# A change to a kernel

A Trainium2 kernel in raw Bass. Each change is traced through the code before it is run; then its result is given, and at the end why.

## The inputs

From the reference program:

~~~python
kernel_name = 'mk_adj_resnorm_d2_adj_r2_f76ee5'
~~~

The reference program's inputs, by name, type and shape:

~~~text
x: float32 [16, 512, 128]
adj: float32 [16, 512, 512]
nodemask: float32 [16, 512]
L0_gnn_weight: float32 [5, 128, 128]
L0_gnn_w_ih: float32 [384, 128]
L0_gnn_w_hh: float32 [384, 128]
L0_gnn_b_ih: float32 [384]
L0_gnn_b_hh: float32 [384]
L1_gnn_W1: float32 [5, 128, 256]
L1_gnn_b1: float32 [5, 256]
L1_gnn_W2: float32 [5, 256, 128]
L1_gnn_b2: float32 [5, 128]
L1_gnn_fusion_w: float32 [5]
~~~

## The kernel

This version passes the check below. Parts that the changes do not touch are left out, as marked.

~~~python
from contextlib import ExitStack
from math import e as EULER
import concourse.bass as bass
from concourse import mybir
ALU = mybir.AluOpType
ACT = mybir.ActivationFunctionType
AX_X = mybir.AxisListType.X
F32 = mybir.dt.float32
F16 = mybir.dt.float16
F8 = mybir.dt.float8e4
U32 = mybir.dt.uint32
P = 128
B, N, D = 16, 512, 128
L = 5
NI = N // P
K = B * L
GROUPS = [list(range(25)), [0, 1, 2, 3, 4, 5, 6, 7, 8], [0, 9, 10, 11, 12, 13, 14],
          [6, 7, 8, 12, 13, 14], [3, 4, 5, 9, 10, 11]]
G = len(GROUPS)
HID = 256
NH = HID // P
Q = 4
S = P // Q
NC = B // Q
EPS = 1e-5
# ... lines 26 to 63 left out
TAIL = NC - 1
SLOT = [Q * sum(len(m) for m in GROUPS[1:g]) for g in range(1, G + 1)]
# ... lines 66 to 74 left out
EARLY = K - 2
assert E0 == Q * TAIL
COLS_OF = [slice(S if t >= K - Q else 0, N) for t in range(K)]
ROWS_OF = [S if max(m) >= S // 2 else S // 2 for m in GROUPS]
# ... lines 79 to 81 left out
COL = [sum(Q * r for r in ROWS_OF[:g]) for g in range(G + 1)]
def batch_stage(k, half):
    for name, at in BATCH_AT.items():
# ... lines 85 to 95 left out
def graph_net_kernel(nc, x, adj, nodemask, weight, w_ih, w_hh, b_ih, b_hh, W1, b1, W2, b2, fusion_w, out):
    ctx = ExitStack()
    with ctx:
# ... lines 99 to 102 left out
        def sem(name):
            return ctx.enter_context(nc.semaphore(name))
# ... lines 105 to 118 left out
        WC = sb("WC", [P, L, 2, 3, D], F16)
# ... lines 120 to 126 left out
        COLS = sb("COLS", [P, rows_1 + G * NH], F32)
# ... lines 128 to 130 left out
        B1 = COLS[:, rows_1:].rearrange("p (g j) -> p g j", g=G)
# ... lines 132 to 134 left out
        MV = sb("MV", [P, 4 + NC, NI, 2], F32)
        VE = sb("VE", [P, 4 + NC, NI + 1], F32)
        RS = sb("RS", [P, 4 + NC, NI + 1], F32)
        NB = sb("NB", [P, 4, NI + 1], F32)
        NHALF = sb("NHALF", [P, G * NC], F32)
# ... lines 140 to 151 left out
        W1S = sb("W1S", [P, G, HID], F32)
        W2S = sb("W2S", [P, G, NH, D], F32)
        B2S = sb("B2S", [P, G, D], F32)
        YT = sb("YT", [P, COL[G]], F32)
        H1 = sb("H1", [P, NH, G, P], F32)
# ... lines 157 to 175 left out
        pZ = pb("pZ", [P, N])
# ... lines 177 to 179 left out
        pC = pb("pC", [P, N])
# ... lines 181 to 189 left out
        AGE = as_flat[:, 7 * D:8 * D].bitcast(F16).rearrange("p (h q n) -> p h q n", h=2, q=Q)
# ... lines 191 to 203 left out
        GM = as_part(848, PACK)
        BR = as_part(976, PACK)
# ... lines 206 to 210 left out
        LAST_BANKS = [pA2[:, 1, :], pC, pA2[:, 0, :], pC, pA2[:, 1, :], pR, pZ]
        LAST_PARTS = [slice(0, 3), slice(3, G)]
# ... lines 213 to 252 left out
        BD_STEPS = 4 + Q
        bd_p = sem("bd_p")
        am_p = sem("am_p")
        zero_p = sem("zero_p")
# ... lines 257 to 266 left out
        z_mm = sem("z_mm")
# ... lines 268 to 285 left out
        f_var = sem("f_var")
        f_rs = sem("f_rs")
        f_nb = sem("f_nb")
        f_sc = sem("f_sc")
        f_x1 = sem("f_x1")
        f_on = sem("f_on")
        f_dn = sem("f_dn")
        f_dv = sem("f_dv")
        c_mm = sem("c_mm")
        c_ea = sem("c_ea")
        g_mm = sem("g_mm")
        g_ea = sem("g_ea")
        g_gp = sem("g_gp")
        g_dv = sem("g_dv")
        g_fu = sem("g_fu")
        g_z = sem("g_z")
        g_rs = sem("g_rs")
        g_zo = sem("g_zo")
# ... lines 304 to 325 left out
        def _(sp):
# ... lines 327 to 331 left out
            def load_a(b):
                sp.dma_start(AS[:, b % 3, :, :], adj[b, :, :].rearrange("(i p) n -> p i n", p=P)).then_inc(ld_a[b % 3], 16)
# ... lines 334 to 356 left out
            def store_y(b):
                sp.wait_ge(f_on, b + 1)
                if E0 <= b < B - 2:
                    sp.wait_ge(f_dn, b - E0 + 1)
                if b >= B - 2:
                    sp.wait_ge(f_dv, b - B + 3)
                sp.dma_start(out[b, S:P, :], Y[S:P, b % 4, 0, :]).then_inc(st_y[b % 4], 16)
                sp.dma_start(out[b, P:N, :].rearrange("(i p) d -> p i d", p=P),
                             Y[:, b % 4, 1:NI, :]).then_inc(st_y[b % 4], 16)
            def store_z(c):
                sp.wait_ge(g_zo, 1)
                sp.dma_start(out[Q * c:Q * c + Q, 0:S, :], FUB[:, c, :]).then_inc(st_z, 16)
# ... lines 369 to 371 left out
            for i in range(NI):
                sp.dma_start(AS[:, 0, i, :], adj[0, i * P:(i + 1) * P, :]).then_inc(ld_a0[i], 16)
            sp.wait_ge(ld_wi, 32)
            load_x(1)
            load_a(1)
            load_x(2)
# ... lines 378 to 384 stand in the diff
                        turn_back(b)
                for b in range(B):
                    if t == FINAL[b] + SCALED[b] + 5:
                        store_y(b)
            for b in range(B - 4):
                if FINAL[b] + SCALED[b] + 5 >= K:
# ... lines 391 to 399 left out
        def _(pool):
# ... lines 401 to 407 left out
            g_.memset(NHALF[:, :], -0.5)
# ... lines 409 to 419 left out
            def first_state(t):
# ... lines 421 to 426 left out
                g_.tensor_tensor(H[:, b, :], HT[:, b, 0, :], HT[:, b, 1, :], ALU.add).then_inc(hm, 1)
            def kept_share(k):
# ... lines 429 to 434 left out
                cs = COLS_OF[k]
                g_.tensor_tensor(ZH[:, cs], Z[:, cs], H[:, b, cs], ALU.mult).then_inc(zh_p, 1)
            def halves(b):
# ... lines 438 to 440 left out
                g_.tensor_tensor(YM[:, :, :], y_halves(b)[:, 0], y_halves(b)[:, 1], ALU.add).then_inc(f_sum, 1)
# ... lines 442 to 445 left out
            def residual(b):
# ... lines 447 to 450 left out
                g_.tensor_tensor(Y[:, b % 4, :, :], YM[:, :, :], XR[:, b % 3, :, :], ALU.add).then_inc(f_y, 1)
            def inverse_root(b):
# ... lines 453 to 455 left out
                if b < E0:
                    pool.wait_ge(f_mv, b + 1)
                    g_.tensor_scalar(VE[:, w, 0:NI], MV[:, w, :, 1], 1.0 + EPS, EPS * EPS, ALU.mult, ALU.add)
                    g_.tensor_scalar(VE[:, w, NI:NI + 1], MV[:, w, 0:1, 1], EPS, None, ALU.add).then_inc(f_sc, 1)
                    pool.wait_ge(f_sc, 3 * b + 1)
                    g_.tensor_tensor(RS[:, w, :], VE[:, w, :], NHALF[:, 0:NI + 1], ALU.pow).then_inc(f_sc, 1)
                    pool.wait_ge(f_sc, 3 * b + 2)
                    g_.tensor_tensor(VE[:, w, 0:NI], MV[:, w, :, 0], RS[:, w, 0:NI], ALU.mult)
                    g_.tensor_tensor(VE[:, w, NI:NI + 1], MV[:, w, 0:1, 0], RS[:, w, NI:NI + 1], ALU.mult).then_inc(f_sc, 1)
                    pool.wait_ge(f_sc, 3 * b + 3)
# ... lines 466 to 472 stand in the diff
            def inverse_roots_batch():
                pool.wait_ge(g_z, 3)
                g_.tensor_tensor(RS[:, 4:4 + TAIL, 0], VE[:, 4:4 + TAIL, 0], NHALF[:, 0:TAIL], ALU.pow).then_inc(g_rs, 1)
            def prepare_batch(k):
                at = [sum(len(m) for m in GROUPS[1:g]) for g in range(1, G + 1)]
                if k == 55:
# ... lines 479 to 485 left out
                elif k == 56:
                    for g in range(1, G):
                        n, j = len(GROUPS[g]), 0
                        dst = SEL[:, SLOT[g - 1]:SLOT[g]].rearrange("p (q j) -> p q j", q=Q)
                        src = IDF[:, :].rearrange("p (q n) -> p q n", q=Q)
# ... lines 491 to 494 left out
                elif k == 58:
                    g_.tensor_copy(BDA[:, :, 0:P].rearrange("p c (q n) -> p c q n", q=Q), BD[:, 0, 0:TAIL, :, :])
                elif 59 <= k < 61:
                    for g in ((1, 2), (3, 4))[k - 59]:
                        j = 0
                        dst = BDA[:, :, P + SLOT[g - 1]:P + SLOT[g]].rearrange("p c (q j) -> p c q j", q=Q)
# ... lines 501 to 503 left out
                    if g == G - 1:
# ... lines 505 to 507 left out
                        g_.tensor_scalar(rows, rows, IDF[:, BIAS_ROW:BIAS_ROW + 1], None, ALU.add).then_inc(g_gp, 1)
                elif k == 57:
                    for g in range(1, G):
                        part = GM[:, SLOT[g - 1]:SLOT[g]]
                        last = g_.affine_select(out=part, in_=part, compare_op=ALU.is_ge, fill=0.0, base=-SLOT[g - 1],
# ... lines 513 to 515 left out
                    for g in range(1, G):
                        part = GM[:, SLOT[g - 1]:SLOT[g]]
                        last = g_.affine_select(out=part, in_=part, compare_op=ALU.is_ge, fill=0.0, base=SLOT[g] - 1,
                                                pattern=[[0, SLOT[g] - SLOT[g - 1]]], channel_multiplier=-1)
                    last.then_inc(g_gp, 1)
                    for g in range(1, G):
                        part = BR[:, SLOT[g - 1]:SLOT[g]]
                        last = g_.affine_select(out=part, in_=part, compare_op=ALU.not_equal, fill=1.0,
# ... lines 524 to 526 left out
            def early_messages(k):
                g_.tensor_copy(HP[:, GRAPH[k] - E0, :], H[:, GRAPH[k], 0:S])
                if k == K - 2:
                    g_.tensor_copy(HP[:, Q - 1, :], H[:, B - 1, 0:S])
                pool.wait_ge(ag_lo, k + 1)
                g_.tensor_copy(AGE[:, :, GRAPH[k] - E0, :], AG[:, k % 2, :, 0:S]).then_inc(e_ag, 1)
            def early_share():
                pool.wait_ge(e_z, 1)
                g_.tensor_tensor(ZHE.rearrange("p (q n) -> p q n", q=Q), ZE.rearrange("p (q n) -> p q n", q=Q),
                                 HP, ALU.mult).then_inc(e_zh, 1)
            def early_root():
                pool.wait_ge(e_var, 3)
                g_.tensor_tensor(RS[:, 4 + TAIL, 1:2], VE[:, 4 + TAIL, 1:2], NHALF[:, 0:1], ALU.pow).then_inc(e_rs, 1)
# ... lines 540 to 551 left out
            def prepare(k):
                if k == 6:
                    pool.wait_ge(fw_x, 1)
                    g_.tensor_tensor(FW[:, :], EC[:, :], FX[:, :], ALU.pow).then_inc(fw_p, 1)
                elif k == 7:
                    pool.wait_ge(wc_mm, L)
                    g_.memset(BD[:, :, :, :, :].rearrange("p g c q s -> p (g c q s)"), 0.0)
                    g_.memset(H1[:, :, :, :].rearrange("p h g n -> p (h g n)"), 0.0).then_inc(zero_p, 1)
                elif 8 <= k < 8 + G:
                    g = k - 8
                    if g == 0:
                        pool.wait_ge(ld_c, 16 * Q)
# ... lines 564 to 577 left out
                elif 24 <= k < 24 + G:
# ... lines 579 to 581 left out
                    g_.tensor_scalar(W2S[:, g, :, :].rearrange("p j e -> p (j e)"),
                                     W2S[:, g, :, :].rearrange("p j e -> p (j e)"),
                                     FW[:, g:g + 1], None, ALU.mult).then_inc(w2_p, 1)
# ... lines 585 to 645 left out
        def _(pe):
            mm = nc.tensor.matmul
            tr = nc.tensor.transpose
            pe.wait_ge(ident, 2)
            for _ in range(WARM_UP):
                mm(pHN[:, 0:P], IDF[:, :], IDF[:, :], start=True, stop=True)
# ... lines 652 to 656 left out
            def merge(l, bank):
                mm(bank[:, 0:3 * D], WLT[:, l, :], WIT, start=True, stop=True).then_inc(wc_mm, 1)
            def aggregate(k):
# ... lines 660 to 666 left out
                for i in range(NI):
# ... lines 668 to 671 left out
                    for h in range(2):
                        last = mm(pA2[:, k % 2, :], NAT[:, k % 2, h, i, :], A8[:, b, i, :],
                                  start=(h == 0 and i == 0), stop=(h == 1 and i == NI - 1))
                last.then_inc(ag_mm, 1)
            def split_product(bank, w_hi, w_lo, v_hi, v_lo, start, stop):
                mm(bank, w_hi, v_hi, start=start, stop=False)
                mm(bank, w_hi, v_lo, start=False, stop=False)
                return mm(bank, w_lo, v_hi, start=False, stop=stop)
            def gates_of_state(k, between=lambda: None):
                b = GRAPH[k]
                cs = COLS_OF[k]
                ht = [HT[:, b, h, cs] for h in range(2)]
# ... lines 684 to 690 left out
                split_product(pHN[:, cs], WH[:, 0, 2, :], WH[:, 1, 2, :], ht[0], ht[1], True, True)
                if k > 0:
                    pe.wait_ge(sig_r, k)
                split_product(pR[:, cs], WH[:, 0, 0, :], WH[:, 1, 0, :], ht[0], ht[1], True, False)
                between()
                if k > 0:
                    pe.wait_ge(sig_z, k)
                split_product(pZ[:, cs], WH[:, 0, 1, :], WH[:, 1, 1, :], ht[0], ht[1], True, False)
            def first_gates_of_state():
# ... lines 700 to 703 left out
                for bank, g in banks:
                    mm(bank[:, :], WH[:, 0, g, :], hi, start=True, stop=False)
                pe.wait_ge(x_lo, 1)
                for bank, g in banks:
                    mm(bank[:, :], WH[:, 0, g, :], lo, start=False, stop=False)
                pe.wait_ge(wh_lo, 1)
                for bank, g in banks:
# ... lines 711 to 717 stand in the diff
                if k == NEW_LAYER[l]:
# ... lines 719 to 729 stand in the diff
                for i in range(NI):
                    for h in range(2):
                        last = mm(AGC, NAT[:, (K - 1) % 2, h, i, :], A8[:, B - 1, i, 0:S],
                                  start=(h == 0 and i == 0), stop=(h == 1 and i == NI - 1))
                last.then_inc(e_ac, 1)
            def early_gates():
                ht = [HT[:, E0:E0 + Q, h, 0:S] for h in range(2)]
                ag = [AGE[:, h, :, :] for h in range(2)]
                wh = [[WH[:, h, g, :] for g in range(3)] for h in range(2)]
                wc = [[WC[:, L - 1, h, g, :] for g in range(3)] for h in range(2)]
                banks = [t.rearrange("p (q n) -> p q n", q=Q) for t in (pRE, pHNE, pZE, pINE)]
                def product(bank, w, g, v, start, stop):
                    mm(bank, w[0][g], v[0], start=start, stop=False)
                    mm(bank, w[0][g], v[1], start=False, stop=False)
                    return mm(bank, w[1][g], v[0], start=False, stop=stop)
                pe.wait_ge(e_ag, Q - 1)
# ... lines 746 to 748 left out
                product(banks[0], wc, 0, ag, False, True)
                product(banks[2], wh, 1, ht, True, False)
                product(banks[2], wc, 1, ag, False, True).then_inc(e_mm, 1)
                product(banks[3], wc, 2, ag, True, True).then_inc(e_mm, 1)
# ... lines 753 to 755 left out
            def back(b):
                pe.wait_ge(h_v, FINAL[b] + 1)
                if b == BY_DMA:
                    pe.wait_ge(g_dv, 1)
                if b == E0:
                    pe.wait_ge(g_fu, 2)
                if b == B - 1:
                    pe.wait_ge(t_v, K)
                elif b > BY_DMA:
                    pe.wait_ge(f_ym, b)
                for i in range(NI):
                    last = tr(BACK_BANKS[b][:, i * P:(i + 1) * P], H[:, b, i * P:(i + 1) * P], IDF[:, :])
                last.then_inc(f_mm, 1)
            def conv_a(c, bank):
                pe.wait_ge(ag_lo, K)
                pe.wait_ge(e_x, 1)
# ... lines 772 to 781 stand in the diff
                    for h in range(NH):
                        last = mm(bank[:, j * P:(j + 1) * P], H1[:, h, g, :], W2S[:, g, h, :],
                                  start=(h == 0), stop=(h == NH - 1))
                    if j == 0:
                        behind_first()
                last.then_inc(c_mm, 1)
            def conv_d(c, groups, bank, biased=False):
                for j, g in enumerate(groups):
                    last = mm(bank[:, j * P:(j + 1) * P], BD[:, g, c, :, :].rearrange("p q n -> p (q n)"), S2[:, g, :],
                              start=not biased, stop=not biased or j == len(groups) - 1)
                last.then_inc(c_mm, 1)
            def conv_sum(groups, bank):
                for g in groups:
                    last = mm(bank, IDF[:, :], H1[:, 0, g, :], start=False, stop=(g == G - 1))
                if g == G - 1:
                    last.then_inc(c_mm, 1)
            def biases(groups, bank):
                pe.wait_ge(b2_v, 1)
                mm(bank, IDF[:, :], B2S[:, groups, :].rearrange("p g e -> p (g e)"), start=True, stop=False)
            wide = [t[:, 0:TAIL * P].rearrange("p (c x) -> p c x", c=TAIL) for t in (pC, pF)]
            short = pF[:, 0:TAIL * PACK].rearrange("p (c x) -> p c x", c=TAIL)
            def batch(stage):
                if stage == "prep":
# ... lines 805 to 808 left out
                    mm(short, SEL, BDA[:, :, P:WIDE], start=True, stop=True).then_inc(g_mm, 1)
                elif stage == "A01":
                    pe.wait_ge(f_x1, 2 * Q)
                    pe.wait_ge(g_ea, BATCH_EA["selt"])
                    pe.wait_ge(g_dv, 1)
                    for c in range(2):
                        last = mm(pC[:, c * WIDE:(c + 1) * WIDE], X1[:, c, :], BDA[:, c, :], start=True, stop=True)
                    last.then_inc(g_mm, 1)
                elif stage == "A2":
                    pe.wait_ge(f_x1, TAIL * Q)
                    pe.wait_ge(g_ea, BATCH_EA["A01"])
                    mm(pC[:, 0:WIDE], X1[:, 2, :], BDA[:, 2, :], start=True, stop=True).then_inc(g_mm, 1)
                elif stage in ("B0", "B1"):
                    h = int(stage[1])
                    pe.wait_ge(g_ea, BATCH_EA["B0a" if h else "A2"])
                    mm(wide[0], W1S[:, 0, h * P:(h + 1) * P], YTB[:, :, 0:P], start=True, stop=True).then_inc(g_mm, 1)
                    if h == 0:
                        pe.wait_ge(f_ym, E0)
                    else:
                        pe.wait_ge(g_ea, BATCH_EA["B0b"])
                    for g in range(1, G):
                        last = mm(packed(short, g), W1S[:, g, h * P:(h + 1) * P], packed(YTB[:, :, P:WIDE], g),
                                  start=True, stop=True)
                    last.then_inc(g_mm, 1)
                elif stage == "S":
                    pe.wait_ge(w2_p, G)
                    pe.wait_ge(g_ea, BATCH_EA["B1a"])
                    for h in range(NH):
                        last = mm(wide[0], W2S[:, 0, h, :], H1B[:, h, :, 0:P], start=(h == 0), stop=(h == NH - 1))
                    last.then_inc(g_mm, 1)
                    pe.wait_ge(g_ea, BATCH_EA["B1b"])
                    for g in range(1, G):
                        for h in range(NH):
# ... lines 842 to 861 left out
                elif stage == "sum":
                    pe.wait_ge(g_ea, BATCH_EA["Db"])
                    mm(pF[:, 0:TAIL * D], SELT, RDB, start=True, stop=True).then_inc(g_mm, 1)
            def between(k):
                if k == 2:
                    pe.wait_ge(ld_wl, 16)
                    pe.wait_ge(cols_v, 1)
                    for l in range(1, L):
                        last = tr(pC[:, (l - 1) * D:l * D], WL[:, l, :], IDF[:, :])
                    last.then_inc(wl_t, 1)
                if 3 <= k < L + 2:
                    l = k - 2
                    if l == 1:
                        pe.wait_ge(wl_v, 1)
                    else:
                        pe.wait_ge(wc_lo, l - 1)
                    merge(l, pF if l % 2 else pC)
# ... lines 879 to 896 left out
            gates_of_messages(0)
            aggregate(1)
            for k in range(1, K):
                if at := batch_stage(k, 0):
                    batch(at)
                for b in range(B):
                    if k == FINAL[b] + 2 and BY_DMA <= b < E0:
                        back(b)
                if k == EARLY:
                    early_gates()
                if k == EARLY + 1:
                    conv_a(TAIL, LAST_BANKS[0])
                if 2 < k < K - 1:
                    aggregate(k + 1)
                gates_of_state(k)
                between(k)
                if at := batch_stage(k, 1):
                    batch(at)
                if k == EARLY - 1:
                    early_aggregate()
                    back(E0)
                if k == EARLY:
                    early_back()
# ... lines 920 to 940 stand in the diff
            pe.wait_ge(c_ea, 5)
            conv_d(TAIL, range(3, G), LAST_BANKS[6], True)
            pe.wait_ge(c_ea, 6)
            conv_sum(range(0, 3), FUT)
            pe.wait_ge(c_ea, 7)
            conv_sum(range(3, G), FUT)
        @block.scalar
        def _(act):
            fn = nc.scalar.activation
# ... lines 950 to 954 left out
            def load_weights(k):
                if k == 3:
                    act.dma_start(FW[:, :], fusion_w.partition_broadcast(P)).then_inc(ld_f, 16)
                if 4 <= k < 4 + Q:
                    q = k - 4
                    act.dma_start(AB[S * q:S * q + S, :, :],
                                  adj.rearrange("(c q) n m -> q n c m", q=Q)[q, 0:S, :, 0:S]).then_inc(ld_c, 16)
# ... lines 962 to 965 left out
                if k == 14:
                    act.dma_start(W1S[:, :, :], W1.rearrange("g d e -> d g e")).then_inc(ld_g, 16)
                if k == 18:
                    act.dma_start(W2S[:, :, :, :], W2.rearrange("g (j h) e -> h g j e", j=NH)).then_inc(ld_g, 16)
                if k == EARLY - 12:
                    act.wait_ge(a_cast, 2 * (B - 1))
                    act.dma_start(XE, x[E0:E0 + Q, 0:S, :]).then_inc(ld_e, 16)
            def load_a(b):
                if b == 3:
                    act.wait_ge(a0_cast, NI)
                else:
                    act.wait_ge(a_cast, 2 * (b - 3))
                act.dma_start(AS[:, b % 3, :, :], adj[b, :, :].rearrange("(i p) n -> p i n", p=P)).then_inc(ld_a[b % 3], 16)
# ... lines 979 to 982 left out
            def natural_hi(t):
# ... lines 984 to 989 left out
                fn(NAT[:, t % 2, 0, :, :], XS[:, b % 3, :, :], ACT.Copy).then_inc(nat_hi, 1)
            def transposed_hi(t, bank):
                act.wait_ge(x_t, t + 1)
                fn(HT[:, t, 0, :], bank[:, :], ACT.Copy).then_inc(x_hi, 1)
            def merged_hi(l, bank):
                act.wait_ge(wc_mm, l + 1)
                fn(WC[:, l, 0, :, :].rearrange("p g d -> p (g d)"), bank[:, 0:3 * D], ACT.Copy,
                   scale=WSCALE).then_inc(wc_hi, 1)
            def aggregated_hi(k):
# ... lines 999 to 1001 left out
                fn(AG[:, k % 2, 0, :], pA2[:, k % 2, :], ACT.Copy).then_inc(ag_hi, 1)
            def state_hi(k):
                act.wait_ge(h_v, k + 1)
                fn(HT[:, GRAPH[k], 0, :], H[:, GRAPH[k], :], ACT.Copy).then_inc(h_hi, 1)
            def reset_gate(k):
# ... lines 1007 to 1009 left out
                cs = COLS_OF[k]
                fn(R[:, cs], pR[:, cs], ACT.Sigmoid, bias=BRZ[:, 0:1], scale=UNSCALE).then_inc(sig_r, 1)
            def update_gate(k):
                act.wait_ge(z_mm, k + 1)
# ... lines 1014 to 1016 left out
                cs = COLS_OF[k]
                fn(Z[:, cs], pZ[:, cs], ACT.Sigmoid, bias=BRZ[:, 1:2], scale=UNSCALE).then_inc(sig_z, 1)
            def new_gate(k):
                act.wait_ge(u_v, k + 1)
                cs = COLS_OF[k]
                fn(pIN[:, cs], T[:, cs], ACT.Tanh, bias=BI[:, 2:3], scale=UNSCALE).then_inc(n_a, 1)
            def masked(b):
                act.wait_ge(f_mm, b - BY_DMA + 1)
                act.wait_ge(f_y, b)
                for i in range(NI):
                    last = fn(YM[:, i, :], BACK_BANKS[b][:, i * P:(i + 1) * P], ACT.Copy, scale=MASK[:, b, i:i + 1])
                last.then_inc(f_ym, 1)
            def early_hi():
                act.wait_ge(e_ac, 1)
                fn(AGE[:, 0, Q - 1, :], AGC, ACT.Copy).then_inc(e_hi, 1)
            def early_gate(out, bank, bias, done):
                act.wait_ge(e_mm, 1)
                fn(out, bank, ACT.Sigmoid, bias=bias, scale=UNSCALE).then_inc(done, 1)
            def early_new():
                act.wait_ge(e_t, 2)
                fn(pINE, TE, ACT.Tanh, bias=BI[:, 2:3], scale=UNSCALE).then_inc(e_n, 1)
            def normalise(b, blocks=range(NI)):
                w = b % 4
                act.wait_ge(f_nb, b + 1)
                if b < E0:
                    n = b % Q
                    fn(X1[S * n:S * n + S, b // Q, :], Y[0:S, w, 0, :], ACT.Identity,
                       bias=NB[0:S, w, NI:NI + 1], scale=RS[0:S, w, NI:NI + 1]).then_inc(f_x1, 1)
                    blocks = list(blocks)[1:] + [0]
                for i in blocks:
                    if b < E0 and i == 0:
                        act.wait_ge(f_x1, b + 1)
                    last = fn(Y[:, w, i, :], Y[:, w, i, :], ACT.Identity,
                              bias=NB[:, w, i:i + 1], scale=RS[:, w, i:i + 1])
                last.then_inc(f_on, 1)
# ... lines 1052 to 1065 stand in the diff
            def batch(stage):
                if stage == "prep":
                    act.wait_ge(g_mm, BATCH_MM["selt"])
                    fn(SELT, pC[:, 0:P], ACT.Copy).then_inc(g_ea, 1)
                elif stage == "A01":
                    act.wait_ge(g_mm, BATCH_MM["A01"])
                    fn(YTB[:, 0:2, :].rearrange("p c x -> p (c x)"), pC[:, 0:2 * WIDE], ACT.Copy).then_inc(g_ea, 1)
                elif stage == "A2":
                    act.wait_ge(g_mm, BATCH_MM["A2"])
                    fn(YTB[:, 2, :], pC[:, 0:WIDE], ACT.Copy).then_inc(g_ea, 1)
                elif stage in ("B0", "B1"):
# ... lines 1077 to 1079 left out
                    fn(H1B[:, h, :, 0:P], wide[0], ACT.Relu, bias=B1[:, 0, h:h + 1]).then_inc(g_ea, 1)
                    act.wait_ge(g_mm, BATCH_MM[stage + "b"])
                    for g in range(1, G):
                        last = fn(packed(H1B[:, h, :, P:WIDE], g), packed(short, g), ACT.Relu, bias=B1[:, g, h:h + 1])
                    last.then_inc(g_ea, 1)
                elif stage == "S":
# ... lines 1086 to 1088 left out
                    fn(STB[:, :, 0:P].rearrange("p c (q n) -> p c q n", q=Q)[:, :, :, 0:n],
                       wide[0].rearrange("p c (q n) -> p c q n", q=Q)[:, :, :, 0:n], ACT.Copy).then_inc(g_ea, 1)
                    act.wait_ge(g_mm, BATCH_MM["Sb"])
                    fn(STB[:, :, P:WIDE], short, ACT.Copy).then_inc(g_ea, 1)
                elif stage == "T":
                    for j, name in enumerate(("Ta", "Tb")):
                        act.wait_ge(g_mm, BATCH_MM[name])
                        fn(S2B[:, :, j, :], wide[j], ACT.Copy).then_inc(g_ea, 1)
                elif stage == "D":
                    act.wait_ge(g_mm, BATCH_MM["Db"])
                    fn(RDB, pF[:, 0:TAIL * D], ACT.Relu).then_inc(g_ea, 1)
# ... lines 1100 to 1106 left out
            fn(FS[:, 3:4], ONE[:, 0:1], ACT.Sigmoid)
# ... lines 1108 to 1110 left out
            fn(WH[:, 0, :, :].rearrange("p g d -> p (g d)"), pA2[:, 1, 0:3 * D], ACT.Copy,
               scale=WSCALE).then_inc(wh_hi, 1)
            act.wait_ge(wi_t, 1)
            fn(WT, pIN[:, :], ACT.Copy).then_inc(wi_v, 1)
            merged_hi(0, pIN)
            natural_hi(1)
            aggregated_hi(0)
            transposed_hi(1, pF)
# ... lines 1119 to 1128 stand in the diff
                if k + 3 < K and LAYER[k + 3] == 0:
                    natural_hi(k + 3)
                load_weights(k)
                for b in range(B):
                    if b >= 4 and k == LOAD_A_AT[b]:
                        load_a(b)
# ... lines 1135 to 1138 left out
                if at := batch_stage(k, 0):
                    batch(at)
                for b in range(B):
                    if k == FINAL[b] + SCALED[b] + 1 and b < E0:
                        normalise(b)
                if SPLIT[k - 1]:
                    state_hi(k - 1)
                if 3 <= k < L + 2:
                    merged_hi(k - 2, pF if (k - 2) % 2 else pC)
                if at := batch_stage(k, 1):
                    batch(at)
                if k == EARLY - 1:
# ... lines 1151 to 1164 stand in the diff
                if k == EARLY - 1:
# ... lines 1166 to 1172 stand in the diff
                act.wait_ge(c_mm, 4 + part)
                n = (groups.stop - groups.start) * D
                fn(S2[:, groups, :].rearrange("p g e -> p (g e)"), LAST_BANKS[3 + part][:, 0:n],
                   ACT.Copy).then_inc(c_ea, 1)
            for part, groups in enumerate(LAST_PARTS):
                act.wait_ge(c_mm, 6 + part)
                n = (groups.stop - groups.start) * D
                fn(H1[:, 0, groups, :].rearrange("p g e -> p (g e)"), LAST_BANKS[5 + part][:, 0:n],
                   ACT.Relu).then_inc(c_ea, 1)
            normalise(B - 2, range(2))
            normalise(B - 1, range(2, NI))
            act.wait_ge(z_o, 1)
            act.dma_start(out[E0:B, 0:S, :], ZO[:, :]).then_inc(st_z, 16)
        @block.vector
        def _(dve):
# ... lines 1188 to 1196 left out
            def split_lo(dst_hi, dst_lo, bank):
                return v.scalar_tensor_tensor(out=dst_lo, in0=bank[:, 0:3 * D].rearrange("p (g d) -> p g d", g=3),
                                              scalar=WSCALE, in1=dst_hi, op0=ALU.mult, op1=ALU.subtract)
# ... lines 1200 to 1206 left out
            def cast_half(b, h):
                dve.wait_ge(ld_a[b % 3], 16 * (b // 3 + (b % 3 > 0)))
                v.tensor_scalar(A8[:, b, 2 * h:2 * h + 2, :].rearrange("p i n -> p (i n)"),
                                AS[:, b % 3, 2 * h:2 * h + 2, :].rearrange("p i n -> p (i n)"), 0.0, None,
                                ALU.not_equal, saturate=False).then_inc(a_cast, 1)
# ... lines 1212 to 1215 left out
            def candidate(k):
                cs = COLS_OF[k]
                dve.wait_ge(sig_r, k + 1)
                v.scalar_tensor_tensor(out=T[:, cs], in0=pHN[:, cs], scalar=BHN[:, 0:1], in1=R[:, cs],
                                       op0=ALU.add, op1=ALU.mult).then_inc(t_v, 1)
                dve.wait_ge(t_v, k + 1)
                dve.wait_ge(in_mm, k + 1)
                v.tensor_tensor(T[:, cs], pIN[:, cs], T[:, cs], ALU.add).then_inc(u_v, 1)
            def new_state(k):
                cs = COLS_OF[k]
                dve.wait_ge(n_a, k + 1)
                v.scalar_tensor_tensor(out=pIN[:, cs], in0=Z[:, cs], scalar=1.0, in1=pIN[:, cs],
                                       op0=ALU.subtract, op1=ALU.mult).then_inc(e_v, 1)
                dve.wait_ge(e_v, k + 1)
                dve.wait_ge(zh_p, k + 1)
                v.tensor_tensor(H[:, GRAPH[k], cs], ZH[:, cs], pIN[:, cs], ALU.subtract).then_inc(h_v, 1)
            def early_lo():
                dve.wait_ge(e_hi, 1)
                v.tensor_tensor(AGE[:, 1, Q - 1, :], AGC, AGE[:, 0, Q - 1, :], ALU.subtract).then_inc(e_lo, 1)
            def early_candidate():
                dve.wait_ge(e_r, 1)
                dve.wait_ge(e_mm, 2)
                v.scalar_tensor_tensor(out=TE, in0=pHNE, scalar=BHN[:, 0:1], in1=RE,
                                       op0=ALU.add, op1=ALU.mult).then_inc(e_t, 1)
                dve.wait_ge(e_t, 1)
                v.tensor_tensor(TE, pINE, TE, ALU.add).then_inc(e_t, 1)
            def early_state():
                dve.wait_ge(e_n, 1)
                v.scalar_tensor_tensor(out=pINE, in0=ZE, scalar=1.0, in1=pINE,
                                       op0=ALU.subtract, op1=ALU.mult).then_inc(e_h, 1)
# ... lines 1246 to 1248 left out
            def early_stats():
                dve.wait_ge(e_tr, 1)
                dve.wait_ge(ld_e, 16)
                v.scalar_tensor_tensor(out=YE, in0=pA2[:, 0, 0:P], scalar=ME, in1=XE,
                                       op0=ALU.mult, op1=ALU.add).then_inc(e_y, 1)
# ... lines 1254 to 1256 left out
                v.bn_aggr(MV[:, 4 + TAIL, 1, :], ZST[:, :]).then_inc(e_var, 1)
                dve.wait_ge(e_var, 2)
                v.tensor_scalar(VE[:, 4 + TAIL, 1:2], MV[:, 4 + TAIL, 1:2, 1], EPS, None, ALU.add).then_inc(e_var, 1)
            def early_x():
                dve.wait_ge(e_rs, 1)
                v.tensor_scalar(X1[:, TAIL, :], YE, MV[:, 4 + TAIL, 1, 0:1], RS[:, 4 + TAIL, 1:2],
                                ALU.subtract, ALU.mult).then_inc(e_x, 1)
            def masked(b):
# ... lines 1265 to 1271 left out
                v.tensor_tensor(YM[:, :, :], src, MASK[:, b, :].unsqueeze(2).to_broadcast([P, NI, D]), ALU.mult).then_inc(f_ym, 1)
# ... lines 1273 to 1277 left out
            def variances(b):
                w = b % 4
                dve.wait_ge(f_st, b + 1)
                if b >= 4:
                    dve.wait_ge(f_nb, b - 3)
                for i in range(NI):
                    last = v.bn_aggr(MV[:, w, i, :], ST[:, i, :])
                last.then_inc(f_mv, 1)
# ... lines 1286 to 1293 stand in the diff
                stats_of_rows(b)
                variances(b)
            def scales(b):
                w = b % 4
                dve.wait_ge(f_rs, b - E0 + 1)
                v.scalar_tensor_tensor(out=NB[:, w, 0:NI], in0=MV[:, w, :, 0], scalar=-1.0, in1=RS[:, w, 0:NI],
                                       op0=ALU.mult, op1=ALU.mult).then_inc(f_nb, 1)
            def normalise(b, blocks):
                w = b % 4
                for i in blocks:
                    last = v.tensor_scalar(Y[:, w, i, :], Y[:, w, i, :], MV[:, w, i, 0:1], RS[:, w, i:i + 1],
                                           ALU.subtract, ALU.mult)
                last.then_inc(f_dv, 1)
            def masked_residual(b):
# ... lines 1308 to 1310 left out
                for i in range(NI):
                    last = v.scalar_tensor_tensor(out=Y[:, b % 4, i, :], in0=BACK_BANKS[b][:, i * P:(i + 1) * P],
                                                  scalar=MASK[:, b, i:i + 1], in1=XR[:, b % 3, i, :],
                                                  op0=ALU.mult, op1=ALU.add)
# ... lines 1315 to 1319 left out
            def softmax_scale():
                dve.wait_ge(fw_p, 1)
                link(v.tensor_reduce(FS[:, 2:3], FW[:, :], AX_X, ALU.add))
                link(v.reciprocal(FS[:, 0:1], FS[:, 2:3]))
                link(v.tensor_scalar(FW[:, :], FW[:, :], FS[:, 0:1], None, ALU.mult))
            def sum_degrees():
                dve.wait_ge(am_p, 1)
                link(v.tensor_reduce(DG[0], AMF, AX_X, ALU.add))
                link(v.tensor_scalar(DG[2], DG[0], 0.0, None, ALU.is_equal))
                v.tensor_tensor(DG[0], DG[0], DG[2], ALU.add)
                link(v.tensor_scalar(DG[1], DG[2], -1.0, 1.0, ALU.mult, ALU.add))
                link(v.transpose(CMT[:, :, :].bitcast(U32).rearrange("p g s -> p (g s)"),
                                 CM[:, :, :].bitcast(U32).rearrange("p g s -> p (g s)")))
                v.tensor_tensor(DG[2].rearrange("p (g c) -> p g c", g=G), DG[1].rearrange("p (g c) -> p g c", g=G),
                                CMT[:, :, 0:1].to_broadcast([P, G, NC]), ALU.mult).then_inc(deg_v, 1)
            def transpose_adjacency():
# ... lines 1336 to 1338 left out
                link(v.tensor_tensor(MS[:, :], FW[:, :], CMT[:, :, 0], ALU.mult))
            def scale_biases():
                dve.wait_ge(ld_g, 64)
                for g in range(G):
                    last = v.tensor_scalar(B2S[:, g, :], B2S[:, g, :], MS[:, g:g + 1], None, ALU.mult)
                last.then_inc(b2_v, 1)
                dve.wait_ge(b2_v, 1)
            def prepare(k):
# ... lines 1347 to 1351 left out
                if k == 3:
                    for q in range(Q):
                        v.tensor_copy(ONE[S * q:S * q + S, 1:2], MASK[0:S, E0 + q, 0:1])
                    for q in range(Q):
                        last = v.tensor_copy(I32[S * q:S * q + S, :], IDF[S * q:S * q + S, S * q:S * q + S])
# ... lines 1357 to 1368 left out
            def batch_matrices():
# ... lines 1370 to 1372 left out
                v.tensor_tensor(blocks, pF[:, 0:TAIL * PACK].rearrange("p (c x) -> p c x", c=TAIL),
                                GM[:, None, :].to_broadcast([P, TAIL, PACK]), ALU.mult)
                v.tensor_scalar(STB[:, :, BIAS_ROW], pC[:, P:P + 1].to_broadcast([P, TAIL]), FW[:, 0:1], None, ALU.mult)
                link(v.tensor_tensor(STB[:, :, WIDE:WIDE + G - 1],
                                     pC[:, None, P + 1:P + G].to_broadcast([P, TAIL, G - 1]),
                                     FW[:, None, 1:G].to_broadcast([P, TAIL, G - 1]), ALU.mult))
                v.tensor_tensor(blocks, blocks, BR[:, None, :].to_broadcast([P, TAIL, PACK]), ALU.add).then_inc(g_dv, 1)
            def batch_first():
                dve.wait_ge(g_mm, BATCH_MM["Da"])
                v.scalar_tensor_tensor(out=FUB[:, :, :], in0=wide[0], scalar=0.0, in1=X1[:, 0:TAIL, :],
                                       op0=ALU.max, op1=ALU.add).then_inc(g_fu, 1)
            def batch_sum():
                dve.wait_ge(g_mm, BATCH_MM["sum"])
                dve.wait_ge(g_fu, 1)
                v.tensor_tensor(FUB[:, :, :], wide[1], FUB[:, :, :], ALU.add).then_inc(g_fu, 1)
# ... lines 1388 to 1392 left out
                for c in range(TAIL):
                    last = v.bn_aggr(MV[:, 4 + c, 0, :], ZSTB[:, c, :])
                last.then_inc(g_z, 1)
                dve.wait_ge(g_z, 2)
                v.tensor_scalar(VE[:, 4:4 + TAIL, 0], MV[:, 4:4 + TAIL, 0, 1], EPS, None, ALU.add).then_inc(g_z, 1)
            def batch_normalise():
                dve.wait_ge(g_rs, 1)
                for c in range(TAIL):
                    last = v.tensor_scalar(FUB[:, c, :], FUB[:, c, :], MV[:, 4 + c, 0, 0:1], RS[:, 4 + c, 0:1],
                                           ALU.subtract, ALU.mult)
                last.then_inc(g_zo, 1)
            def stats_z():
                dve.wait_ge(c_mm, 8)
                v.bn_stats(ZST[:, :], FUT).then_inc(z_v, 1)
                dve.wait_ge(z_v, 1)
                v.bn_aggr(MV[:, 4 + TAIL, 0, :], ZST[:, :]).then_inc(z_v, 1)
                dve.wait_ge(z_v, 2)
                v.tensor_scalar(VE[:, 4 + TAIL, 0:1], MV[:, 4 + TAIL, 0:1, 1], EPS, None, ALU.add).then_inc(z_v, 1)
            def normalise_z():
                dve.wait_ge(z_p, 1)
                v.tensor_scalar(ZO[:, :], FUT, MV[:, 4 + TAIL, 0, 0:1], RS[:, 4 + TAIL, 0:1],
                                ALU.subtract, ALU.mult).then_inc(z_o, 1)
# ... lines 1415 to 1424 left out
            v.tensor_tensor(BRZ[:, :], BI[:, 0:2], BH[:, 0:2], ALU.add)
            v.tensor_scalar(BHN[:, :], BH[:, 2:3], WSCALE, None, ALU.mult).then_inc(cols_v, 1)
            aggregated_lo(0)
            transposed_lo(1, pF)
            cast_half(1, 0)
            cast_half(1, 1)
            candidate(0)
            aggregated_lo(1)
            for k in range(1, K):
                new_state(k - 1)
# ... lines 1435 to 1440 stand in the diff
                if k == 1:
                    cast_half(2, 0)
                    cast_half(2, 1)
                if k == EARLY - 1:
                    early_lo()
                if k == EARLY:
                    early_stats()
                    dve.wait_ge(f_mv, E0)
                    stats_of_rows(E0)
# ... lines 1450 to 1463 stand in the diff
                    if k == CAST_AT[b]:
                        cast_half(b, 0)
                if k == BATCH_AT["prep"][0]:
                    batch_matrices()
                if k == BATCH_AT["D"][0]:
                    batch_first()
# ... lines 1470 to 1473 left out
                for b in range(B):
                    if k == FINAL[b] + TURNED[b] and b < E0:
                        masked(b)
                    if k == FINAL[b] + TURNED[b] + 1 and b < E0:
                        if b < BY_DMA:
                            stats_of_rows(b)
                        else:
                            stats(b)
                if k == EARLY - 1:
                    early_candidate()
                if k == EARLY:
# ... lines 1485 to 1493 stand in the diff
            scales(B - 2)
            normalise(B - 2, range(2, NI))
            stats_z()
            scales(B - 1)
            normalise(B - 1, range(2))
            normalise_z()
# ... lines 1500 to 1515 left out
~~~

## The check

Each version is built for the chip and then run in the instruction-level simulator with its race detector on. The run must end, and the outputs must be finite and agree with the reference within bounds. A version can fail by a data race, a semaphore race, a deadlock, NaN or inf, wrong values, a read of memory that it has not written, or a refusal by the build. The simulator fills memory that was never written with NaN and refuses most reads of bytes that still belong to an earlier tile.

## Change 1, to the kernel above

~~~diff
--- before.py
+++ after.py
@@ -378,7 +378,7 @@
             load_a(2)
             load_x(3)
             sp.dma_start(WL[:, 1:L, :], weight[1:L, :, :].rearrange("l d e -> d l e")).then_inc(ld_wl, 16)
-            for t in range(2, K):
+            for t in [2, 4, 3, *range(5, K)]:
                 transpose(t)
                 for b in range(BY_DMA):
                     if t == FINAL[b] + 4:
@@ -466,7 +466,7 @@
                     g_.tensor_scalar(NB[:, w, :], VE[:, w, :], -1.0, None, ALU.mult).then_inc(f_nb, 1)
                     return
                 pool.wait_ge(f_var, b - E0 + 1)
-                g_.tensor_tensor(RS[:, w, :], VE[:, w, :], NHALF[:, 0:NI + 1], ALU.pow).then_inc(f_rs, 1)
+                g_.tensor_tensor(RS[:, w, 0:NI], VE[:, w, 0:NI], NHALF[:, 0:NI], ALU.pow).then_inc(f_rs, 1)
             def inverse_root_z():
                 pool.wait_ge(z_v, 3)
                 g_.tensor_tensor(RS[:, 4 + TAIL, 0:1], VE[:, 4 + TAIL, 0:1], NHALF[:, 0:1], ALU.pow).then_inc(z_p, 1)
@@ -711,7 +711,7 @@
                     mm(bank[:, :], WH[:, 1, g, :], hi, start=False, stop=(bank is pHN))
                 first_messages()
                 split_product(pZ[:, :], WH[:, 0, 1, :], WH[:, 1, 1, :], hi, lo, True, False)
-            def gates_of_messages(k, between=lambda: None):
+            def gates_of_messages(k):
                 l, cs = LAYER[k], COLS_OF[k]
                 ag = [AG[:, k % 2, h, cs] for h in range(2)]
                 wc = [[WC[:, l, h, g, :] for g in range(3)] for h in range(2)]
@@ -719,11 +719,13 @@
                     pe.wait_ge(wc_lo, l + 1)
                 pe.wait_ge(ag_lo, k + 1)
                 split_product(pR[:, cs], wc[0][0], wc[1][0], ag[0], ag[1], False, True).then_inc(r_mm, 1)
-                split_product(pZ[:, cs], wc[0][1], wc[1][1], ag[0], ag[1], False, True).then_inc(z_mm, 1)
-                between()
+                if k < K - 1:
+                    split_product(pZ[:, cs], wc[0][1], wc[1][1], ag[0], ag[1], False, True).then_inc(z_mm, 1)
                 if k > 0:
                     pe.wait_ge(h_v, k)
                 split_product(pIN[:, cs], wc[0][2], wc[1][2], ag[0], ag[1], True, True).then_inc(in_mm, 1)
+                if k == K - 1:
+                    split_product(pZ[:, cs], wc[0][1], wc[1][1], ag[0], ag[1], False, True).then_inc(z_mm, 1)
             def early_aggregate():
                 pe.wait_ge(turn[(K - 1) % 2], 16 * ((K - 1) // 2))
                 pe.wait_ge(g_fu, 2)
@@ -772,10 +774,13 @@
                 mm(bank[:, 0:COL[1]], X1[:, c, :], BD[:, 0, c, :, :], start=True, stop=True)
                 mm(bank[:, COL[1]:COL[G]].rearrange("p (g q n) -> p g q n", g=G - 1, q=Q), X1[:, c, :],
                    BD[:, 1:G, c, :, 0:S // 2], start=True, stop=True).then_inc(c_mm, 1)
-            def conv_b(h, bank):
-                for g in range(G):
-                    last = mm(bank[:, COL[g]:COL[g + 1]], W1S[:, g, h * P:(h + 1) * P], YT[:, COL[g]:COL[g + 1]],
-                              start=True, stop=True)
+            def conv_b(groups, bank):
+                n = COL[groups.stop] - COL[groups.start]
+                for g in range(groups.start, groups.stop):
+                    for h in range(NH):
+                        at = h * n + COL[g] - COL[groups.start]
+                        last = mm(bank[:, at:at + COL[g + 1] - COL[g]], W1S[:, g, h * P:(h + 1) * P],
+                                  YT[:, COL[g]:COL[g + 1]], start=True, stop=True)
                 last.then_inc(c_mm, 1)
             def conv_s(groups, bank, behind_first=lambda: None):
                 for j, g in enumerate(groups):
@@ -920,21 +925,23 @@
                     back(E0 + 1)
                 if k == EARLY + 1:
                     pe.wait_ge(c_ea, 1)
-                    conv_b(0, LAST_BANKS[1])
-                    gates_of_messages(k, lambda: back(E0 + 2))
+                    conv_b(LAST_PARTS[0], LAST_BANKS[1])
+                    gates_of_messages(k)
                 else:
                     gates_of_messages(k)
                 if k <= 2:
                     aggregate(k + 1)
-            conv_b(1, LAST_BANKS[2])
+            back(E0 + 2)
+            conv_b(LAST_PARTS[1], LAST_BANKS[2])
             pe.wait_ge(sig_r, K)
             biases(LAST_PARTS[0], LAST_BANKS[5][:, 0:3 * D])
             pe.wait_ge(sig_z, K)
             biases(LAST_PARTS[1], LAST_BANKS[6][:, 0:2 * D])
             pe.wait_ge(f_ym, B - 1)
             mm(FUT, IDF[:, :], X1[:, TAIL, :], start=True, stop=False)
+            pe.wait_ge(c_ea, 2)
+            conv_s(range(0, 3), LAST_BANKS[3], lambda: back(B - 1))
             pe.wait_ge(c_ea, 3)
-            conv_s(range(0, 3), LAST_BANKS[3], lambda: back(B - 1))
             conv_s(range(3, G), LAST_BANKS[4])
             pe.wait_ge(c_ea, 4)
             conv_d(TAIL, range(0, 3), LAST_BANKS[5], True)
@@ -1052,14 +1059,17 @@
             def read_a(c, bank):
                 act.wait_ge(c_mm, 1)
                 fn(YT[:, :], bank[:, 0:COL[G]], ACT.Copy).then_inc(c_ea, 1)
-            def read_b(c, h, bank):
-                act.wait_ge(c_mm, 2 + h)
-                if h == 0:
-                    act.wait_ge(zero_p, 1)
-                for g in range(G):
-                    last = fn(H1[:, h, g, :].rearrange("p (q n) -> p q n", n=S)[:, :, 0:ROWS_OF[g]],
-                              bank[:, COL[g]:COL[g + 1]].rearrange("p (q n) -> p q n", q=Q), ACT.Relu,
-                              bias=B1[:, g, h:h + 1])
+            def read_b(part, bank):
+                act.wait_ge(c_mm, 2 + part)
+                act.wait_ge(zero_p, 1)
+                groups = LAST_PARTS[part]
+                n = COL[groups.stop] - COL[groups.start]
+                for g in range(groups.start, groups.stop):
+                    for h in range(NH):
+                        at = h * n + COL[g] - COL[groups.start]
+                        last = fn(H1[:, h, g, :].rearrange("p (q n) -> p q n", n=S)[:, :, 0:ROWS_OF[g]],
+                                  bank[:, at:at + COL[g + 1] - COL[g]].rearrange("p (q n) -> p q n", q=Q), ACT.Relu,
+                                  bias=B1[:, g, h:h + 1])
                 last.then_inc(c_ea, 1)
             wide = [t[:, 0:TAIL * P].rearrange("p (c x) -> p c x", c=TAIL) for t in (pC, pF)]
             short = pF[:, 0:TAIL * PACK].rearrange("p (c x) -> p c x", c=TAIL)
@@ -1119,10 +1129,10 @@
             act.wait_ge(cols_v, 1)
             reset_gate(0)
             update_gate(0)
-            load_a(3)
             natural_hi(2)
             new_gate(0)
             aggregated_hi(1)
+            load_a(3)
             for k in range(1, K):
                 if 2 < k < K - 1:
                     aggregated_hi(k + 1)
@@ -1151,14 +1161,13 @@
                     early_hi()
                 if k == EARLY + 1:
                     read_a(TAIL, LAST_BANKS[0])
+                    read_b(0, LAST_BANKS[1])
                 reset_gate(k)
                 update_gate(k)
                 if k == 1:
                     natural_hi(3)
                 if EARLY - 1 <= k <= EARLY:
                     masked(E0 + k - EARLY + 1)
-                if k == EARLY + 1:
-                    read_b(TAIL, 0, LAST_BANKS[1])
                 new_gate(k)
                 if k <= 2:
                     aggregated_hi(k + 1)
@@ -1166,7 +1175,7 @@
                     early_gate(RE, pRE, BRZ[:, 0:1], e_r)
                     early_gate(ZE, pZE, BRZ[:, 1:2], e_z)
                     early_new()
-            read_b(TAIL, 1, LAST_BANKS[2])
+            read_b(1, LAST_BANKS[2])
             normalise(E0, range(2, NI))
             normalise(E0 + 1, range(2))
             for part, groups in enumerate(LAST_PARTS):
@@ -1286,8 +1295,7 @@
                 if b < E0:
                     return
                 dve.wait_ge(f_mv, b + 1)
-                v.tensor_scalar(VE[:, w, 0:NI], MV[:, w, :, 1], 1.0 + EPS, EPS * EPS, ALU.mult, ALU.add)
-                v.tensor_scalar(VE[:, w, NI:NI + 1], MV[:, w, 0:1, 1], EPS, None, ALU.add).then_inc(f_var, 1)
+                v.tensor_scalar(VE[:, w, 0:NI], MV[:, w, :, 1], 1.0 + EPS, EPS * EPS, ALU.mult, ALU.add).then_inc(f_var, 1)
             def stats(b):
                 if b > 0:
                     dve.wait_ge(f_mv, b)
@@ -1435,6 +1443,7 @@
                 if k == EARLY:
                     early_state()
                 if k == 2:
+                    cast_half(3, 0)
                     cast_half(3, 1)
                 if 2 < k < K - 1:
                     aggregated_lo(k + 1)
@@ -1450,14 +1459,13 @@
                     early_x()
                 if k == EARLY + 1:
                     stats(E0 + 1)
+                    scales(E0)
                 for b in range(B):
                     if b >= 4 and k == CAST_AT[b] + 1:
                         cast_half(b, 1)
                     if k == FINAL[b] + TURNED[b] + 2 and b < BY_DMA:
                         variances(b)
                 candidate(k)
-                if k == 1:
-                    cast_half(3, 0)
                 if k <= 2:
                     aggregated_lo(k + 1)
                 for b in range(4, B):
@@ -1485,9 +1493,8 @@
                     variances(E0)
                 prepare(k)
             masked(B - 2)
+            scales(B - 3)
             new_state(K - 1)
-            scales(B - 4)
-            scales(B - 3)
             stats(B - 2)
             masked_residual(B - 1)
             stats(B - 1)
~~~

### Trace

1. Hunks in order.
 - SP issues `transpose(t)` in the order 2, 4, 3, 5 and on (sems `turn[0]`, `turn[1]`; NAT, HT).
 - Pool `inverse_root` for b >= E0 raises only RS[:, w, 0:NI].
 - PE `gates_of_messages` loses `between`; at k = K-1 the pZ product follows pIN.
 - `conv_b` is split by groups instead of by h (pC, then pA2[:, 0]).
 - `back(E0 + 2)` follows `gates_of_messages(K-1)`; `conv_s(range(0, 3))` waits `c_ea` 2, and the wait for 3 follows it.
 - ACT `read_b` is split by part; part 0 goes before `reset_gate(K-1)`. `load_a(3)` goes behind `aggregated_hi(1)`.
 - DVE: one VE write for `f_var`; `cast_half(3, 0)` moves to k = 2; `scales(E0)` to k = K-1; `scales(B-3)` ahead of `new_state(K-1)`.

2. Transposes. K = 80. `pe.wait_ge(turn[(K - 1) % 2], 16 * ((K - 1) // 2))` is 16*39, and odd t from 3 to 79 are 39 values, so each t adds 16 to its parity's semaphore. In the new order turn[0] gets 2, 4, 6 and turn[1] gets 3, 5, 7: order within each parity is unchanged, so a count names the same transposes. Can t = 4 in front of t = 3 block? t = 4 plausibly needs slot 0 of NAT after `aggregate(2)`, which PE issues at the end of its k = 1, and state 0 from `new_state(0)`, first in DVE's k = 1. PE's k = 1 needs graph 1, which is transposed by PE (`transposed_hi(1, pF)`), not t = 3. The body of `transpose` and the Pool loop are left out; the printed lines give no cycle.

3. `load_a(3)` and the casts. ACT now runs `new_gate(0)` (u_v 1, from `candidate(0)` before DVE's loop), `aggregated_hi(1)`, then the load, which waits `a0_cast` NI. DVE waits for it at k = 2: `16 * (b // 3 + (b % 3 > 0))` = 16 on ld_a[0]. DVE's earlier work does not need the load. Cast order is still 1, 2, 3, so `a_cast` counts hold; `aggregate(3)` comes at the end of PE's k = 2, behind both halves. No cycle: of the casts of graphs 1, 2 and 3, ACT's wait for `aggregate(1)` needs only graph 1's.

4. Column NI for b >= E0. Does anything read RS[:, w, NI] there? `scales` reads 0:NI, DVE `normalise` reads i:i+1, ACT uses column NI only under `if b < E0`. Pool's power reads VE 0:NI, which the single `tensor_scalar` wrote with `f_var` attached. One increment per b remains, so `f_var` b-E0+1 is still met properly.

5. `conv_b` shapes. ROWS_OF = [32, 16, 16, 16, 16], so COL = 0, 128, 192, 256, 320, 384. Part 0: n = 256; h = 0 covers 0-255 as 128, 64, 64; h = 1 covers 256-511. That is exactly 512 fp32, one bank. Part 1: n = 128; group 3 at 0 and 128, group 4 at 64 and 192, ending at 256. `read_b` computes the same `at`. Each product is one matmul with start=True; the Trainium skill's PSUM page says start clears written-bits, not data, so the earlier slices survive.

6. pC now reaches columns 384-511. Could an older user still read them? PE waits `c_ea` 1, set by `read_a`, which follows `conv_a`, which follows `e_x`. Thus ACT's early gates and masks and DVE's work up to `early_x`, new_state(78) included, lie before it. Batch readers on those engines are earlier still.

7. k = 79 on PE and ACT. PE: conv_a, state gates, wait c_ea 1, conv_b part 0 (c_mm 2), r_mm, wait h_v 79, pIN, then z_mm 80. ACT: read_a, read_b(0) on c_mm 2, reset_gate on r_mm, update_gate on z_mm 80, new_gate. `h_v` 79 comes from `new_state(78)`, at the head of DVE's k = 79, needing new_gate(78) only. Every wait points backwards. pZ's accumulation keeps its start in `gates_of_state`; pIN is another bank, so its start cannot clear pZ's bits.

8. `scales(E0)` before `candidate(79)`. It waits `f_rs` 1, from Pool's `inverse_root(E0)`, fed by `variances(E0)` at k = EARLY. If Pool puts kept_share(79) first, that needs sig_z 80, reachable by step 7 without candidate(79). If Pool puts residual(B-2) first, it would need masked(B-2), behind candidate(79), and block. Pool's order is left out; residual(E0+1) must already precede `stats(E0 + 1)`, and no printed line puts B-2 before E0's root.

9. `scales(B-3)` before `new_state(79)`: waits f_rs 2, fed by `stats(E0 + 1)` at k = 79. masked(B-2) is ahead of it, so even a Pool residual(B-2) ahead of that root can run. masked(B-2) needs back(E0+2), which PE issues after pZ with h_v 79 and f_ym 14, both reachable.

10. NB[:, 0] is written earlier. Can ACT's normalise(8) still be reading it? `variances(E0)` waits f_nb 9, and Y slot 0 was refilled by residual 12 after graph 8's normalise had to be stored. Behind n_a 79 as well, so ordered.

11. Weaker wait before `conv_s(range(0, 3))`. It writes pC and reads H1 groups 0-2, both halves: read_b(0) gives both at c_ea 2. But `back(B - 1)` now runs before c_ea 3; does it land in pA2[:, 0], still being read by read_b(1)? Its special wait `pe.wait_ge(t_v, K)` is the release of pHN, which the candidate's first op reads, so that bank is indicated; BACK_BANKS itself is left out. conv_s for groups 3, 4 writes pA2[:, 1] after c_ea 3.

12. `back(E0 + 2)` bank. In the old order conv_b(1) followed without a wait on masked(B-2), so the bank is not pA2[:, 0]; conv_b(0) was pending in pC, so not pC. FUT waits `f_ym` B-1 = 15 before writing. biases wait sig_r and sig_z 80, so pR and pZ are free.

13. Counts at the tail: c_mm 1 conv_a, 2-3 conv_b, 4-5 conv_s, 6-7 conv_d, 8 sum; ACT waits 2+part, 4+part, 6+part. c_ea 1, 2-3, 4-5, 6-7 match PE's waits. H1[:, 0] for groups 0-2 is rewritten after c_mm 6, after conv_s read it. PE's back(B-1) waits h_v 80, which needs nothing later on PE.

14. Weighing: no printed line yields a fault. The riskiest new access is conv_s into pC with back(B-1) behind it under c_ea 2; read_b(0)'s increment and the t_v K wait close it. The open points are Pool's order around inverse_root(E0) and the body of transpose. A pass is forecast.

Verdict before the run: it passes the check (chance of passing: 73 in 100).

### Result

The version passed the check. It also gave the right result on a Trainium2 chip.

## Why change 1 passed

A near version failed with a data race:

~~~text
PsumBankConflict: PSUM bank conflict (core 0): Activation READ(pC) and the earlier PE WRITE(pC) both use PSUM bank 5, partitions 0-31, and nothing orders them: the earlier instruction is PE instruction #2184 and engine Activation is only synchronized with PE instructions through #2179.
Prior Instruction I-4076 :  PE Matmult out=[dt.float32@pC_set+448:[[512, 128], [1, 64]]] in=[dt.float32@YT_set+192:[[384, 128], [1, 64]], dt.float32@W1S_set+640:[[1280, 128], [1, 128]]] start_tensor_calc=True stop_tensor_calc=True tile_size=(128, 128) tile_position=(0, 0)  update:S[c_b]++1
[cut]
~~~

From that version to this one (the hunks that bear on the fault; 4 others are left out):

~~~diff
--- before.py
+++ after.py
@@ -781,6 +780,7 @@
                     for h in range(NH):
                         at = h * n + COL[g] - COL[groups.start]
-                        mm(bank[:, at:at + COL[g + 1] - COL[g]], W1S[:, g, h * P:(h + 1) * P], YT[:, COL[g]:COL[g + 1]],
-                           start=True, stop=True).then_inc(c_b, 1)
+                        last = mm(bank[:, at:at + COL[g + 1] - COL[g]], W1S[:, g, h * P:(h + 1) * P],
+                                  YT[:, COL[g]:COL[g + 1]], start=True, stop=True)
+                last.then_inc(c_mm, 1)
             def conv_s(groups, bank, behind_first=lambda: None):
                 for j, g in enumerate(groups):
@@ -1060,11 +1060,12 @@
                 act.wait_ge(c_mm, 1)
                 fn(YT[:, :], bank[:, 0:COL[G]], ACT.Copy).then_inc(c_ea, 1)
-            def read_b(groups, bank):
+            def read_b(part, bank):
+                act.wait_ge(c_mm, 2 + part)
                 act.wait_ge(zero_p, 1)
+                groups = LAST_PARTS[part]
                 n = COL[groups.stop] - COL[groups.start]
                 for g in range(groups.start, groups.stop):
                     for h in range(NH):
                         at = h * n + COL[g] - COL[groups.start]
-                        act.wait_ge(c_b, NH * g + h + 1)
                         last = fn(H1[:, h, g, :].rearrange("p (q n) -> p q n", n=S)[:, :, 0:ROWS_OF[g]],
                                   bank[:, at:at + COL[g + 1] - COL[g]].rearrange("p (q n) -> p q n", q=Q), ACT.Relu,
~~~

The place most easily broken is `conv_b`, which fills one bank with several matmuls for ACT to read. Part 0 writes six slices into pC, columns 0 to 511. `last.then_inc(c_mm, 1)` sits on the sixth, and `read_b` starts with `act.wait_ge(c_mm, 2 + part)`. ACT's first Relu therefore begins only after PE's whole series has ended.

The near version incremented `c_b` on each matmul and let ACT wait `NH * g + h + 1` before each slice. The data each Relu read was complete, but PE was still writing other columns of the same bank. The message names the write `pC_set+448`, which is group 2, h = 1 (256 + 192): the sixth slice, with ACT synchronized only through #2179. The colliding read is likely the first Relu, which waits `c_b` 1; the message does not name it.

The deciding rule comes from the message and agrees with the Trainium skill's PSUM page: two engines may not use one bank and quadrant at once, even at disjoint columns, so PSUM is guarded by bank rather than by address. Part 1 has the same form in pA2[:, 0] and the same guard. The near version on a chip is not run.

The trace in hindsight. The forecast was right. Steps 5, 7 and 13 carried it: the slices fit 512 columns, ACT reads on `c_mm` 2, and the tail counts 1 to 8 match. Two details are false, though neither changes the forecast. Step 6 counts `new_state(78)` among DVE's work up to `early_x`, but `early_x()` stands in the `if k == EARLY:` block (k = 78), while `new_state(78)` comes at the head of k = 79, after it; `new_state` touches pIN and not pC, so the conclusion on pC stands. Step 7 says `new_state(78)` needs `new_gate(78)` only, but it also has `dve.wait_ge(zh_p, k + 1)`, Pool's `kept_share(78)`. The trace never asked whether ACT could read one slice while PE wrote another in the same bank, although the `c_mm` wait it recorded closes that. Step 2 (the body of `transpose`), step 8 (Pool's order), step 10 (the residual's waits), and steps 11 and 12 (`BACK_BANKS`) rested on left-out lines. The passing run settles the doubts of steps 2 and 8 for this build: no deadlock occurred.

To carry over. When several matmuls fill slices of one PSUM bank and quadrant for another engine, and nothing makes them wait for that engine's reads, check that the reader's first wait is met only once the last matmul into that bank and quadrant has ended; a wait per slice orders the data but leaves the bank shared.
